# A change to a kernel

A Trainium2 kernel in raw Bass. Each change is traced through the code before it is run; then its result is given, and at the end why.

## The inputs

From the reference program:

~~~python
kernel_name = 'mk_xattn_ffn_d4_seqx_r8_2a48ef'
~~~

The reference program's inputs, by name, type and shape:

~~~text
x: float32 [4, 512, 128]
ctx_1024: float32 [4, 77, 128]
mask_Bx1xSxS2_bk1: bool [4, 1, 512, 77]
mask_BxS2_ik0: int32 [4, 77]
mask_1x1xSxS2_bk0: bool [1, 1, 512, 77]
L0_xattn_Wq: float32 [128, 128]
L0_xattn_bq: float32 [128]
L0_xattn_Wk: float32 [128, 128]
L0_xattn_bk: float32 [128]
L0_xattn_Wv: float32 [128, 128]
L0_xattn_bv: float32 [128]
L0_xattn_Wo: float32 [128, 128]
L0_xattn_bo: float32 [128]
L0_ffn_ln_gamma: float32 [128]
L0_ffn_ln_beta: float32 [128]
L0_ffn_gate_w: float32 [8, 128]
L0_ffn_w1: float32 [8, 256, 128]
L0_ffn_w2: float32 [8, 128, 256]
L1_xattn_q_w: float32 [128, 128]
L1_xattn_q_b: float32 [128]
L1_xattn_k_w: float32 [128, 128]
L1_xattn_k_b: float32 [128]
L1_xattn_v_w: float32 [128, 128]
L1_xattn_v_b: float32 [128]
L1_ffn_Wg: float32 [8, 128, 512]
L1_ffn_Wu: float32 [8, 128, 512]
L1_ffn_Wd: float32 [8, 512, 128]
L2_xattn_Wq: float32 [128, 128]
L2_xattn_Wk: float32 [128, 128]
L2_xattn_Wv: float32 [128, 128]
L2_xattn_Wo: float32 [128, 128]
L2_ffn_w1_shared: float32 [128, 512]
L2_ffn_w2_shared: float32 [512, 128]
L2_ffn_w1_routed: float32 [8, 128, 512]
L2_ffn_w2_routed: float32 [8, 512, 128]
L2_ffn_w_router: float32 [128, 8]
L3_xattn_gamma_media: float32 [128]
L3_xattn_beta_media: float32 [128]
L3_xattn_gamma_lat: float32 [128]
L3_xattn_beta_lat: float32 [128]
L3_xattn_Wq: float32 [128, 1024]
L3_xattn_bq: float32 [1024]
L3_xattn_Wkv: float32 [128, 2048]
L3_xattn_bkv: float32 [2048]
L3_xattn_Wo: float32 [1024, 128]
L3_xattn_bo: float32 [128]
L3_ffn_gate_w: float32 [128, 8]
L3_ffn_w1: float32 [8, 128, 512]
L3_ffn_w3: float32 [8, 128, 512]
L3_ffn_w2: float32 [8, 512, 128]
~~~

## The kernel

This version passes the check below. Parts that the changes do not touch are left out, as marked.

~~~python
import concourse.bass as bass
from concourse import mybir
from contextlib import ExitStack
B, S, D = 4, 512, 128
KC = 77
P = 128
NT = B * S // P
TB = 4
NB = NT // TB
EPS = 1e-5
NE = 8
H, HD = 16, 8
HG = 4
NG = H // HG
GW = HG * KC
# ... lines 16 to 19 left out
KS = 96
NEG = -1e30
LH, LD = 8, 128
# ... lines 23 to 34 left out
def build(nc, x_in, ctx_t, ctx_rows, mask0, mask1, mask2, attn_w, cols, rows, gates,
          f0, f1, f2, f3, xw, xcols, out):
    f32, f32r, bf16 = mybir.dt.float32, mybir.dt.float32r, mybir.dt.bfloat16
    i32, u8 = mybir.dt.int32, mybir.dt.uint8
    ALU = mybir.AluOpType
    ACT = mybir.ActivationFunctionType
    AX = mybir.AxisListType
    stack = ExitStack()
    with stack:
        def sb(name, shape, dt=f32):
            return stack.enter_context(nc.sbuf_tensor(name, shape, dt))
        def sem(name):
            return stack.enter_context(nc.semaphore(name))
        def sems(name, n):
            return [sem(f"{name}{i}") for i in range(n)]
        psum = stack.enter_context(nc.psum_tensor("psum", [P, 8 * 512], f32))
        def bank(n, width=512):
            return psum[:, n * 512:n * 512 + width]
        def bcast(ap, n, at):
            ap = ap.unsqueeze(at)
            return ap.broadcast_to([n if d == at else size for d, size in enumerate(ap.shape)])
# ... lines 56 to 84 left out
        pcols = sb("pcols", [P, 8])
# ... lines 86 to 90 left out
        hm32 = sb("hm32", [KS, HG])
        cmask = sb("cmask", [CH, NCH, NG, HG])
        spreadp = sb("spreadp", [KC, GWP])
        spread = spreadp[:, 0:GW].rearrange("k (h c) -> k h c", h=HG)
        kb = sb("kb", [P, 10 * S], f32r)
        kst = kb[0:KS, 0:B * NG * GW].rearrange("r (b g h k) -> r b g h k", b=B, g=NG, h=HG)
        vx = [sb(f"vx{s}", [CH, NCH, H, VC]) for s in range(2)]
        qh = sb("qh", [P, S], f32r)
        ql = sb("ql", [P, S], f32r)
        maskneg = sb("maskneg", [P, NT + 2 * TB, KC], bf16)
        seen = sb("seen", [P, B])
# ... lines 102 to 110 stand in the diff
                 .rearrange("p (g k) -> p g k", g=NG) for s in range(2)]
        act_out = [sb(f"act_out{s}", [P, 512]) for s in range(2)]
        pT = [sb(f"pT{s}", [CH, NCH * P])[:, :] for s in range(2)] + [act_out[s][0:CH, 0:NCH * P] for s in range(2)]
        oT = [act_out[s][:, 384:512] for s in range(2)]
        rden = sb("rden", [P, H])
# ... lines 116 to 121 left out
        kl = wl[:, 0:3 * B * KC].rearrange("p (l k) -> p l k", l=3)
# ... lines 123 to 125 left out
        combs = [shared[:, s * NT * P:(s + 1) * NT * P] for s in range(3)]
        def qst(l, b):
            if l == 0:
                ap = hhl[0:KS, b % 2 * NG * S:(b % 2 + 1) * NG * S]
            else:
# ... lines 131 to 136 stand in the diff
        gh, gl = ghl[:, :, 0:NE], ghl[:, :, NE:2 * NE]
        betaB = sb("betaB", [P, P])
        gbias = sb("gbias", [P, NE])
# ... lines 140 to 146 stand in the diff
        tri = sb("tri", [P, NE, NE], bf16)
        least = sb("least", [P, NE])
        pairs = [w[:, 0:TB * NE * NE].rearrange("p (t a b) -> p t a b", a=NE, b=NE) for w in (ctxT, med)]
        comb_dram = [nc.dram_tensor(f"comb_dram{n}", [NE, NT * P], f32, kind="Internal").ap() for n in range(3)]
        def combT(b):
            return vrows[KS:KS + NE, b % 2 * S:(b % 2 + 1) * S]
        xc = sb("xc", [P, 3 * LH + 5])
        ab = sb("ab", [P, 4 * LH * P], f32r)
        ah, bh, al, bl = [ab[:, j * LH * P:(j + 1) * LH * P] for j in range(4)]
        qcol = sb("qcol", [P, LH])
        ycol = sb("ycol", [P, 1])
        xwraw = [wraw[:, 0:2048], shared[:, 2048:4096]]
# ... lines 159 to 168 left out
        xprob = [shared[:, s * KW:s * KW + KEYS] for s in range(XS)]
        x_loaded, ctx_loaded, small_loaded = sem("x_loaded"), sem("ctx_loaded"), sem("small_loaded")
        mask_loaded, late_loaded, out_stored, consts = (
            sem("mask_loaded"), sem("late_loaded"), sem("out_stored"), sem("consts"))
        dve_step, pool_step = sem("dve_step"), sem("pool_step")
        mv_ready, rs_ready, xn_ready, r2_ready = sem("mv_ready"), sem("rs_ready"), sem("xn_ready"), sem("r2_ready")
        xT_ps, xh_done, xl_done = sem("xT_ps"), sem("xh_done"), sem("xl_done")
# ... lines 176 to 182 stand in the diff
        vx_ps, vx_ready = sem("vx_ps"), sem("vx_ready")
        s_ready, s_used, p_ready = sem("s_ready"), sem("s_used"), sem("p_ready")
        pt_ready, pt_done, pv_done = sem("pt_ready"), sem("pt_done"), sem("pv_done")
        o_used, ont_ready, ot_done, out_ready, x_upd = (
            sem("o_used"), sem("ont_ready"), sem("ot_done"), sem("out_ready"), sem("x_upd"))
        cmv_ready, med_ready, med_ps, med_f, med_hi, med_lo = (
            sem("cmv_ready"), sem("med_ready"), sem("med_ps"), sem("med_f"), sem("med_hi"), sem("med_lo"))
        lg_ps, lg_used, lsub_ready, rank_ready, lexp_ready, comb_ready, combT_ps, combT_done = (
            sem("lg_ps"), sem("lg_used"), sem("lsub_ready"), sem("rank_ready"), sem("lexp_ready"), sem("comb_ready"),
            sem("combT_ps"), sem("combT_done"))
# ... lines 193 to 196 left out
        xwT_ps, xwT_done, ab_ps, ab_hi, ab_lo, cols_ps, cols_done = (
            sem("xwT_ps"), sem("xwT_done"), sem("ab_ps"), sem("ab_hi"), sem("ab_lo"), sem("cols_ps"),
            sem("cols_done"))
        xg_ready = sem("xg_ready")
        wq_ps, wqh_done, wq_ready = sem("wq_ps"), sem("wqh_done"), sem("wq_ready")
        vo_ps, voh_done, vo_ready = sem("vo_ps"), sem("voh_done"), sem("vo_ready")
        xs_ready, xs_max, x_exp, x_rec, x_norm = (
            sem("xs_ready"), sem("xs_max"), sem("x_exp"), sem("x_rec"), sem("x_norm"))
        xt_ready, xt_hi, xt_lo = sem("xt_ready"), sem("xt_hi"), sem("xt_lo")
        xo_ready, xo_done = sem("xo_ready"), sem("xo_done")
        class Steps:
            def __init__(self, eng, s):
                self.eng, self.sem, self.n = eng, s, 0
            def link(self, ins):
                self.n += 1
# ... lines 212 to 218 stand in the diff
        def experts(name, index, route, w_dram, count, U, nf, gated, func, nth):
            f = Experts()
            f.name, f.index, f.route, f.w, f.E, f.U, f.nf, f.gated, f.func, f.nth = (
                name, index, route, w_dram, count, U, nf, gated, func, nth)
            f.wc = nf * P * (3 if gated else 2)
# ... lines 224 to 237 left out
            f.split, f.whi = sem(f"{name}_split"), sem(f"{name}_whi")
            f.g_ready, f.g_used, f.hh_done = sem(f"{name}_g_ready"), sem(f"{name}_g_used"), sem(f"{name}_hh_done")
            if gated:
                f.u_ready, f.hf_done = sem(f"{name}_u_ready"), sem(f"{name}_hf_done")
            f.h_ready, f.h_used, f.y_used = sem(f"{name}_h_ready"), sem(f"{name}_h_used"), sem(f"{name}_y_used")
# ... lines 243 to 253 left out
        def weights(f, e):
            if f is F3 and e == 0:
                return ab[:, 0:f.wc], ab[:, 2048:2048 + f.wc]
            s = slice(e % f.U * f.wc, (e % f.U + 1) * f.wc)
# ... lines 258 to 261 left out
        def place(plan, k, item):
            plan.setdefault(k, []).append(item)
        def turn_plan(f):
            plan = {}
            for b in range(NB):
# ... lines 267 to 274 stand in the diff
            return plan
        for f in FFNS:
            f.turns = turn_plan(f)
            f.end = f.NK + LAG
            f.left = [item for k in sorted(f.turns) if k >= f.end for item in f.turns[k] if item[0] != "norm"]
        def attention_plan(l):
            f = FFNS[l]
            plan = {}
# ... lines 283 to 301 stand in the diff
        for l in range(3):
            ring = {("v", 0): 0}
            for n in range(NSTEP + 1):
                if n < NSTEP:
                    ring[("s", n)] = len(ring)
                for item in APLAN[l].get(n, []):
                    if item[0] != "stats":
                        ring[item] = len(ring)
            RING.append(ring)
            IN_RING.append({r: item for item, r in ring.items()})
        def ring_bank(l, item):
            return 2 * (RING[l][item] % 2)
        def head_plan(f):
            plan = {}
# ... lines 316 to 325 stand in the diff
                place(plan, 2, ("turn_out", 0))
                place(plan, 3, ("project", 0))
# ... lines 328 to 338 stand in the diff
        def banks_of(f):
            if f is F3:
                return (0, 1), (2, 3, 5), (6, 4)
            q = ring_bank(f.nth, ("x", 2))
            o = 2 - q
            if f.gated:
# ... lines 345 to 348 left out
        def h_bank(f, k):
            return bank(f.h_banks[k % 3] if f.gated else f.g_banks[k % 4])
        def y_bank(f, s):
# ... lines 352 to 358 stand in the diff
            for half in range(1, 2 * NB):
                for t in range(5):
                    u = 4 * half - 3 + min(t, 3)
                    place(plan, 5 * u + (1 if t < 4 else 3), ("v", 5 * half + t))
# ... lines 363 to 372 stand in the diff
        first_x = min(k for k in F2.turns if ("x", 0) in F2.turns[k])
        for j in range(len(WFIRST)):
            place(F2.turns, first_x + 2 + 2 * j, ("first", j))
        def score_tile(n):
            return 4 * (n // 5) + n % 5 if n < SLOTS and n % 5 < 4 else None
        def key_cols(b, t):
            return slice(b * KW + t * P, b * KW + (t + 1) * P) if t < 4 else slice(b * KW + S, b * KW + S + KC)
# ... lines 380 to 387 left out
        def routes_in(eng, f, e, b):
            if e < f.U:
                eng.wait_ge(cb_first[b], 16 * sum(g.U for g in FFNS if g.route is not None and g.route <= f.route))
# ... lines 391 to 394 left out
        def _(sp):
            sp.dma_start(ctxT[:], ctx_t).then_inc(ctx_loaded, 16)
            sp.dma_start(aw[:], attn_w).then_inc(ctx_loaded, 16)
            sp.dma_start(pcols[:], cols).then_inc(small_loaded, 16)
            sp.dma_start(prows[:, 0:2, :], bcast(rows[0:2, :], P, 0)).then_inc(small_loaded, 16)
            sp.dma_start(bo[:], rows[2:3, :].broadcast_to([P, D])).then_inc(small_loaded, 16)
            sp.dma_start(x[:], x_in.rearrange("b (t p) d -> p (b t) d", p=P)).then_inc(x_loaded, 16)
            sp.dma_start(m0u, mask0.rearrange("b o (t p) k -> p (b o t) k", p=P)).then_inc(mask_loaded, 16)
            sp.dma_start(m1i, bcast(mask1, P, 0)).then_inc(mask_loaded, 16)
            sp.dma_start(m2u, mask2.rearrange("b o (t p) k -> p (b o t) k", p=P)).then_inc(mask_loaded, 16)
# ... lines 405 to 407 left out
            sp.dma_start(gw[:], gates.rearrange("p (n e) -> p n e", n=3)).then_inc(late_loaded, 16)
            sp.dma_start(xc[:], xcols).then_inc(late_loaded, 16)
            sp.dma_start(crow, ctx_rows.rearrange("b k d -> k b d")).then_inc(late_loaded, 16)
# ... lines 411 to 417 left out
            def stack_queries(l, b):
                sp.wait_ge(q_ready, B * l + b + 1)
                if l and b == 0:
                    sp.wait_ge(kst_ready, B * (l + 1))
# ... lines 422 to 431 left out
            def load_weights(f, e):
                if e >= f.U:
                    sp.wait_ge(f.split, e - f.U + 1)
                elif f is F0:
                    sp.wait_ge(cols_ps, 1)
# ... lines 437 to 445 left out
            def store_routes(f, b):
                sp.wait_ge(combT_done, NB * f.route + b + 1)
                sp.dma_start(comb_dram[f.route][:, ycols(b)], combT(b)).then_inc(comb_stored[b], 16)
            def spread_routes(f, b):
                sp.wait_ge(comb_stored[b], 16 * (f.route + 1))
# ... lines 451 to 499 left out
        def _(pool):
# ... lines 501 to 570 left out
            def rank_routes(f, b):
                r, c = f.route, tiles(b)
                d, m = pairs
                pool.wait_ge(lsub_ready, NB * r + b + 1)
                lg = logits[:, c, :]
                st.link(g.tensor_tensor(out=d, in0=bcast(lg, NE, 2), in1=bcast(lg, NE, 3), op=ALU.subtract))
                st.link(g.tensor_scalar(d, d, 0.0, 1.0, ALU.is_ge, ALU.mult))
                st.link(g.tensor_tensor(out=d, in0=d, in1=bcast(tri[:], TB, 1), op=ALU.mult))
                st.link(g.tensor_tensor(out=m, in0=d, in1=d.rearrange("p t a b -> p t b a"), op=ALU.subtract))
                st.link(g.tensor_tensor(out=d[:, :, :, 0:4], in0=m[:, :, :, 0:4], in1=m[:, :, :, 4:8], op=ALU.add))
                st.link(g.tensor_tensor(out=m[:, :, :, 0:2], in0=d[:, :, :, 0:2], in1=d[:, :, :, 2:4], op=ALU.add))
                st.link(g.tensor_tensor(out=rank[:, c, :], in0=m[:, :, :, 0], in1=m[:, :, :, 1], op=ALU.add))
                st.link(g.tensor_tensor(out=rank[:, c, :], in0=rank[:, c, :], in1=bcast(least[:], TB, 1), op=ALU.add))
                g.tensor_scalar(rank[:, c, :], rank[:, c, :], 0.0, 1.0, ALU.is_lt, ALU.mult).then_inc(rank_ready, 1)
# ... lines 585 to 592 stand in the diff
                weights_in(pool, f, e)
                if e >= f.U and not (f is F3 and e == 2):
                    pool.wait_ge(f.h_used, f.nf * (f.last_of[e - f.U] + 1))
                elif f is F0:
# ... lines 597 to 599 left out
                elif f is F3:
# ... lines 601 to 626 left out
            for b in range(NB):
                pool.wait_ge(xn_ready, b + 1)
                xb = x[:, tiles(b), :]
                g.tensor_tensor(out=xb, in0=xb, in1=bcast(bo[:], TB, 1), op=ALU.add).then_inc(bo_added, 1)
            context_norm()
            for l in range(3):
                f = FFNS[l]
# ... lines 634 to 647 stand in the diff
                    for b in range(B):
                        mask_keys(l + 1, b)
                for e in range(f.U, f.E):
                    split(f, e)
                for b in range(NB):
                    enter(f.index + 1, b, b)
            for m in range(4 * NU):
# ... lines 655 to 663 stand in the diff
            enter(7, 3, 3)
            rank_routes(F3, 3)
            for e in range(F3.U, F3.E):
                split(F3, e)
        @block.scalar
        def _(act):
            a = nc.scalar
            def normalise(n, b):
                act.wait_ge(rs_ready, NB * n + b + 1)
                for t in range(b * TB, (b + 1) * TB):
                    ins = a.activation(xn[:, t, :], x[:, t, :], ACT.Identity, bias=nmr[:, t:t + 1],
                                       scale=rstd[:, t:t + 1])
                ins.then_inc(xn_ready, 1)
            def x_high(n, b, src):
                act.wait_ge(xT_ps, NB * n + b + 1)
                a.activation(xh[:, xcol(b)], src, ACT.Copy).then_inc(xh_done, 1)
# ... lines 680 to 692 left out
            def route_exp(f, b):
                act.wait_ge(lsub_ready, NB * f.route + b + 1)
                a.activation(lexp[:, tiles(b), :], lsub[:, tiles(b), :], ACT.Exp).then_inc(lexp_ready, 1)
            def route_copy(f, b, src):
                act.wait_ge(combT_ps, NB * f.route + b + 1)
                if b >= 2:
                    act.wait_ge(comb_stored[b - 2], 16 * (f.route + 1))
                elif f.route:
                    act.wait_ge(comb_stored[b + 2], 16 * f.route)
                a.activation(combT(b), src[0:NE, :], ACT.Copy).then_inc(combT_done, 1)
# ... lines 703 to 712 left out
            for l in range(3):
                act.wait_ge(k_free, l + 1)
                a.activation(kh[:, l, :], kf, ACT.Copy).then_inc(kh_done, 1)
                if l == 0:
                    act.wait_ge(ctx_loaded, 32)
                    for i, c in enumerate((0, 4, 7)):
                        ins = a.activation(wqh[:, i * P:(i + 1) * P], aw[:, c * P:(c + 1) * P], ACT.Copy)
                    ins.then_inc(wq_hi, 1)
# ... lines 721 to 732 stand in the diff
                         ).then_inc(cols_done, 1)
            def attention(l):
                f, lo = FFNS[l], (0 if l == 0 else 1)
                def softmax(n):
# ... lines 737 to 739 left out
                    t, g = n // 2, slice(2 * (n % 2), 2 * (n % 2) + 2)
# ... lines 741 to 746 left out
                def copy_oT(t):
                    act.wait_ge(ont_ready, NT * lo + t + 1)
                    if t >= 2:
# ... lines 750 to 756 stand in the diff
                            x_high(2 * l, b, bank(7))
                    for what, b in APLAN[l].get(n - 1, []):
                        if what == "c":
                            route_copy(f, b, bank(ring_bank(l, ("c", b))))
# ... lines 761 to 778 left out
                    if l == 0 and n == 8:
                        act.wait_ge(med_f, 1)
                        a.activation(xh[:].rearrange("p (b k) -> p b k", b=B)[:, :, S:KEYS],
                                     med[:].rearrange("p (b k) -> p b k", b=B), ACT.Copy).then_inc(med_hi, 1)
# ... lines 783 to 838 left out
            def wide_high(item):
                what, k = item
                if what == "q":
# ... lines 842 to 844 left out
                    a.activation(wqx[k % 3], bank(7), ACT.Identity, bias=qcol[:, k % LH:k % LH + 1]).then_inc(wqh_done, 1)
# ... lines 846 to 854 left out
            def wide_result(b):
                act.wait_ge(xo_ready, 5 * LH * (b + 1))
# ... lines 857 to 905 left out
        def _(dve):
# ... lines 907 to 912 left out
            def x_low(n, b, src):
                dve.wait_ge(xh_done, NB * n + b + 1)
                v.tensor_tensor(xl[:, xcol(b)], src, xh[:, xcol(b)].bitcast(f32), ALU.subtract).then_inc(xl_done, 1)
            def x_scale(b):
                dve.wait_ge(xT_ps, NB * 6 + b + 1)
                if b >= 2:
                    dve.wait_ge(xl_done, NB * 6 + b - 1)
                v.tensor_scalar(xg[b % 2], bank(7), xc[:, 3 * LH + 3:3 * LH + 4],
                                xc[:, 3 * LH + 4:3 * LH + 5], ALU.mult, ALU.add).then_inc(xg_ready, 1)
            def add_back(f_nth, b, src):
                dve.wait_ge(yT_ps, NB * f_nth + b + 1)
                xb = x[:, tiles(b), :]
                v.tensor_tensor(xb, xb, src.rearrange("p (t d) -> p t d", d=D), ALU.add).then_inc(x_added, 1)
# ... lines 926 to 940 left out
            def take_logits(f, b, src):
# ... lines 942 to 955 left out
                v.tensor_tensor(lsub[:, c, :], lg, bcast(lmax[:, c], NE, 2), ALU.subtract).then_inc(lsub_ready, 1)
            def weigh_routes(f, b):
# ... lines 958 to 964 left out
                v.tensor_tensor(cb, cb, bcast(wsum[:, c], NE, 2), ALU.mult).then_inc(comb_ready, 1)
# ... lines 966 to 973 left out
            for l, c in enumerate((0, 2, None)):
# ... lines 975 to 984 left out
                v.tensor_tensor(vall[:, l, :].rearrange("k (b d) -> k b d", b=B),
                                bank(2 * l + 1)[0:KC, :].rearrange("k (b d) -> k b d", b=B),
                                bcast(prows[0:KC, l, :], B, 1), ALU.add).then_inc(v_done, 1)
                dve.wait_ge(kh_done, l + 1)
                v.tensor_tensor(kl[:, l, :], kf, kh[:, l, :].bitcast(f32), ALU.subtract).then_inc(kl_done, 1)
                if l == 0:
                    dve.wait_ge(wq_hi, 1)
                    for i, cc in enumerate((0, 4, 7)):
                        ins = v.tensor_tensor(wql[:, i * P:(i + 1) * P], aw[:, cc * P:(cc + 1) * P],
                                              wqh[:, i * P:(i + 1) * P].bitcast(f32), ALU.subtract)
                    ins.then_inc(wq_lo, 1)
                    dve.wait_ge(x_loaded, 16)
                    for b in range(NB):
                        first_stats(b)
# ... lines 999 to 1020 stand in the diff
                    c = slice(r * 512, (r + 1) * 512)
# ... lines 1022 to 1032 stand in the diff
                    dve.wait_ge(vx_ps, B * l + b + 1)
                    if b >= 2:
                        dve.wait_ge(pv_done, 2 * NSTEP * l + 16 * (b - 1))
                    v.tensor_tensor(
                        vx[b % 2][:, :, :, 0:HD].rearrange("r j h d -> r (j h) d"),
                        bank(o)[0:CH, 0:NCH * D].rearrange("r (n d) -> r n d", d=HD),
                        bcast(cmask[:].rearrange("r j g h -> r (j g h)"), HD, 2),
                        ALU.mult).then_inc(vx_ready, 1)
                def shift(n):
# ... lines 1042 to 1050 left out
                    v.tensor_tensor(shifted[t % 2][:, g, :].rearrange("p g (h k) -> p g h k", h=HG),
                                    s4, bcast(top, KC, 3), ALU.subtract).then_inc(s_used, 1)
                def norm(t):
# ... lines 1054 to 1062 left out
                def update(t):
                    if l == 0 and t % TB == 0:
                        dve.wait_ge(bo_added, t // TB + 1)
# ... lines 1066 to 1071 left out
                    v.tensor_tensor(x[:, t, :], x[:, t, :], y, ALU.add).then_inc(x_upd, 1)
                def finish(t):
                    dve.wait_ge(x_upd, NT * l + t + 1)
                    if t % TB == TB - 1:
                        st.link(v.bn_stats(stats[:, t, :], x[:, t, :]))
                        batch_stats(t // TB)
                    else:
                        v.bn_stats(stats[:, t, :], x[:, t, :])
                def left(item):
                    what, b = item
                    if what == "back":
# ... lines 1083 to 1094 stand in the diff
                    if n % 2 and n >= 5:
                        norm((n - 5) // 2)
                    for what, b in APLAN[l].get(n - 1, []):
                        if what == "x":
                            x_low(f.index, b, bank(ring_bank(l, ("x", b))))
# ... lines 1100 to 1105 left out
                    for what, b in APLAN[l].get(n - 1, []):
                        if what == "q":
                            q_low(l, b, bank(ring_bank(l, ("q", b))))
                        elif what == "v":
                            values_low(b, ring_bank(l, ("v", b)))
                        elif what == "l":
                            take_logits(f, b, bank(ring_bank(l, ("l", b))))
                        elif what == "m":
# ... lines 1114 to 1121 stand in the diff
                        for b in range(B):
                            ins = v.bn_stats(cstats[:, b, :], crow[:, b, :])
                        st.link(ins)
# ... lines 1125 to 1136 stand in the diff
                    dve.wait_ge(f.g_used, k + 1)
                    dve.wait_ge(f.u_ready, k + 1)
                    v.tensor_tensor(h_bank(f, k), act_out[k % 2][:], h_bank(f, k), ALU.mult).then_inc(f.hf_done, 1)
                def finish_low(k):
                    dve.wait_ge(f.hh_done, k + 1)
                    v.tensor_tensor(hl[k % 4], h_bank(f, k), hh[k % 4].bitcast(f32), ALU.subtract).then_inc(f.h_ready, 1)
# ... lines 1143 to 1162 left out
                for k in range(f.end + 1):
# ... lines 1164 to 1175 left out
                    for what, b in f.head.get(k, []):
                        if what == "values":
                            update, norm, finish = tail
# ... lines 1179 to 1191 left out
                    for what, b in f.head.get(k - 1, []):
                        if what == "x":
                            x_low(f.index, b, bank(7))
# ... lines 1195 to 1201 stand in the diff
                        result(s)
                    for what, b in f.turns.get(k, []):
                        if what == "back" and k < f.end:
                            add_back(f.nth, b, bank(7))
                        elif what == "x" and f is F2 and k < f.end:
# ... lines 1207 to 1211 left out
            def wide_low(item):
                what, k = item
                if what == "q":
                    dve.wait_ge(wqh_done, k + 1)
                    v.scalar_tensor_tensor(wqxl[k % 3], bank(7), qcol[:, k % LH:k % LH + 1],
                                           wqx[k % 3].bitcast(f32), ALU.add, ALU.subtract).then_inc(wq_ready, 1)
                else:
# ... lines 1219 to 1221 left out
                    v.tensor_tensor(vo[half % 2][1][r, c], bank(7)[r, :], vo[half % 2][0][r, c].bitcast(f32),
                                    ALU.subtract).then_inc(vo_ready, 1)
            def wide():
# ... lines 1225 to 1229 left out
                def inverse(m):
                    dve.wait_ge(x_exp, m + 1)
                    z = slice(m % XS, m % XS + 1)
                    v.reciprocal(xrd[:, z], xsum[:, z]).then_inc(x_rec, 1)
                def turned_low(k):
                    dve.wait_ge(xt_hi, k + 1)
                    r = key_rows(k % 5)
                    v.tensor_tensor(hl[k % 4][r, :], bank(5 + k % 2)[r, :], hh[k % 4][r, :].bitcast(f32),
                                    ALU.subtract).then_inc(xt_lo, 1)
                for n in range(SLOTS + TURN):
# ... lines 1240 to 1253 left out
                    for what, b in WPLAN.get(n, []):
                        if what in ("q", "v"):
                            wide_low((what, b))
                        elif what == "back":
                            add_back(F2.nth, b, bank(7))
                        elif what == "x":
# ... lines 1260 to 1266 stand in the diff
                feed(FFNS[l], attention(l))
            wide()
# ... lines 1269 to 1272 left out
        def _(pe):
            mm = nc.tensor.matmul
# ... lines 1275 to 1283 left out
            def turn_x(n, b, dst):
                pe.wait_ge(xn_ready, NB * n + b + 1)
                for t in range(TB):
                    ins = nc.tensor.transpose(dst[:, t * P:(t + 1) * P], xn[:, b * TB + t, :], ident[:])
                ins.then_inc(xT_ps, 1)
# ... lines 1289 to 1297 left out
            def queries(l, b, dst):
                pe.wait_ge(xl_done, NB * 2 * l + b + 1)
                w = slice(l * P, (l + 1) * P)
                mm3(dst, wqh[:, w], wql[:, w], xh[:, xcol(b)], xl[:, xcol(b)]).then_inc(q_ps, 1)
            def route_logits(f, b, dst):
                pe.wait_ge(xl_done, NB * f.index + b + 1)
# ... lines 1304 to 1310 left out
            def turn_routes(f, b, dst):
                pe.wait_ge(comb_ready, NB * f.route + b + 1)
                for t in range(TB):
                    ins = nc.tensor.transpose(dst[0:NE, t * P:(t + 1) * P], comb[:, b * TB + t, :], ident[:])
                ins.then_inc(combT_ps, 1)
            def logits7(f, b):
                route_logits(f, b, use7(lg_used, NB * f.route + b + 1))
            def routes7(f, b):
                turn_routes(f, b, use7(combT_done, NB * f.route + b + 1))
# ... lines 1320 to 1327 stand in the diff
                    ins.then_inc(xwT_ps, 1)
                pe.wait_ge(xwT_done, 3 * r + 3)
                if r:
                    pe.wait_ge(q_ready, 1)
                for e in range(4):
                    c = slice(e * P, (e + 1) * P)
                    ins = mm(bank(4 + 2 * r)[:, c], xwT[:, c], xwT[:, 512 + e * P:512 + (e + 1) * P],
                             start=True, stop=True)
                ins.then_inc(ab_ps, 1)
                if r == 0:
                    pe.wait_ge(late_loaded, 48)
# ... lines 1339 to 1341 left out
                if r:
                    pe.wait_ge(xl_done, 1)
# ... lines 1344 to 1349 left out
            for l, (ck, cv) in enumerate(((1, 2), (5, 6), (8, 9))):
                mm(bank(2 * l, B * KC), aw[:, ck * P:(ck + 1) * P], ctxT[:], start=True, stop=True).then_inc(k_ps, 1)
                for b in range(B):
                    ins = mm(bank(2 * l + 1)[0:KC, b * D:(b + 1) * D], ctxT[:, b * KC:(b + 1) * KC],
# ... lines 1354 to 1356 left out
            turn_x(0, 0, bank(7))
            pe.wait_ge(wq_lo, 1)
            queries(0, 0, bank(6))
# ... lines 1360 to 1374 stand in the diff
                    r = RING[l][item]
                    if r >= 2:
# ... lines 1377 to 1383 left out
                        elif what == "x":
                            pe.wait_ge(xl_done, NB * f.index + k + 1)
                        elif what == "l":
                            pe.wait_ge(lg_used, NB * f.route + k + 1)
                        elif what == "c":
                            pe.wait_ge(combT_done, NB * f.route + k + 1)
                        else:
                            pe.wait_ge(med_f, 1)
# ... lines 1392 to 1398 left out
                def scores(n):
                    t, b = n // 2, n // 8
                    o = ring(("s", n))
                    if n % 8 == 0:
                        pe.wait_ge(kst_ready, B * l + b + 1)
# ... lines 1404 to 1445 left out
                def project(t):
                    pe.wait_ge(ot_done, NT * lo + t + 1)
                    wo = aw[:, (3 if l == 0 else 10) * P:(4 if l == 0 else 11) * P]
                    mm(bank(7)[:, P:2 * P], oT[t % 2], wo, start=True, stop=True).then_inc(out_ready, 1)
                if l:
                    pe.wait_ge(FFNS[l - 1].h_ready, FFNS[l - 1].NK)
                else:
                    pe.wait_ge(xwT_done, 6)
# ... lines 1454 to 1462 stand in the diff
                            enter7(2 * l, b)
                    if n < NSTEP:
# ... lines 1465 to 1475 left out
                    for what, b in APLAN[l].get(n, []):
# ... lines 1477 to 1480 left out
                        elif what == "x":
                            turn_x(f.index, b, bank(ring(("x", b))))
                        elif what == "l":
                            route_logits(f, b, bank(ring(("l", b))))
                        elif what == "c":
                            turn_routes(f, b, bank(ring(("c", b))))
# ... lines 1487 to 1492 stand in the diff
                            ins.then_inc(med_ps, 1)
                return values, turn_out, project
            def feed(f, tail):
                l = f.nth
                def first_up(k):
                    if f is F3:
# ... lines 1499 to 1505 left out
                    if f.gated:
                        if k == 0:
                            pe.wait_ge(xl_done, NB * f.index + 3)
                        elif k == 2:
                            pe.wait_ge(o_used, NT * (l + 1))
                    elif k == 2:
                        pe.wait_ge(xl_done, NB * f.index + 3)
                    elif k == 3:
                        pe.wait_ge(lg_used, NB * f.route + 3)
# ... lines 1515 to 1524 left out
                def up(k):
# ... lines 1526 to 1528 left out
                    if c == 0:
                        pe.wait_ge(f.split, e + 1)
                        pe.wait_ge(xl_done, NB * f.index + b + 1)
# ... lines 1532 to 1545 left out
                def down(k):
# ... lines 1547 to 1560 left out
                    mm(dst, hi[:, o:o + P], hh[k % 4], start=False, stop=(c == f.nf - 1)).then_inc(f.h_used, 1)
# ... lines 1562 to 1598 left out
            def wide_project(item):
                what, k = item
                if what == "q":
# ... lines 1602 to 1604 left out
                    pe.wait_ge(xl_done, NB * 6 + b + 1)
                    mm3(dst, ah[:, w], al[:, w], xh[:, c], xl[:, c]).then_inc(wq_ps, 1)
                else:
# ... lines 1608 to 1611 left out
                    pe.wait_ge(xl_done, NB * 6 + half // 2 + 1)
                    mm3(dst[key_rows(t), :], xh[:, c], xl[:, c], bh[:, w], bl[:, w]).then_inc(vo_ps, 1)
            def wide_attend(k):
# ... lines 1615 to 1623 left out
                mm3(bank(4), vo[half % 2][0][r, c], vo[half % 2][1][r, c], hh[k % 4][r, :], hl[k % 4][r, :],
                    start=(h == 0 and j == 0), stop=(h == LH - 1 and j == 4)).then_inc(xo_ready, 1)
# ... lines 1626 to 1739 left out
~~~

## The check

Each version is built for the chip and then run in the instruction-level simulator with its race detector on. The run must end, and the outputs must be finite and agree with the reference within bounds. A version can fail by a data race, a semaphore race, a deadlock, NaN or inf, wrong values, a read of memory that it has not written, or a refusal by the build. The simulator fills memory that was never written with NaN and refuses most reads of bytes that still belong to an earlier tile. The race detector takes semaphore waits and drains, with what follows from them, as order. Queue order serves between TensorE's matmuls and transposes, except in the row-tile case below; on another engine it does not order a compute instruction's write after an earlier compute instruction's read, whatever the distance. It also counts as data races, when nothing orders them, two engines on one PSUM bank and 32-partition quadrant, reads included; two matmuls from different row tiles of one tiling mode into one bank and quadrant; and two Pool instructions in which different Q7 cores both read or both write the same 16 partitions, the cores being counted from each operand's start partition. A wait on an engine's compute instruction covers its earlier compute instructions. Most reads of SBUF or PSUM bytes last written under another tensor's name are refused, padding included.

## Change 1, to the kernel above

~~~diff
--- before.py
+++ after.py
@@ -102,9 +102,6 @@
         smax = sb("smax", [P, 2, 2 * HG])
         shared = sb("shared", [P, 3 * NT * P])
         m0u = shared[:, 0:NT * KC // 4].bitcast(u8).rearrange("p (t k) -> p t k", k=KC)
-        m1i = shared[:, 512:512 + B * KC].bitcast(i32).rearrange("p (b k) -> p b k", k=KC)
-        m1f = shared[:, 1024:1024 + B * KC].rearrange("p (b k) -> p b k", k=KC)
-        m2u = shared[:, 1536:1536 + TB * KC // 4].bitcast(u8).rearrange("p (t k) -> p t k", k=KC)
         shifted = [shared[:, s * NG * GW:(s + 1) * NG * GW].rearrange("p (g k) -> p g k", g=NG)
                    for s in range(2)]
         probs = [shared[:, 2 * NG * GW + s * NG * GWP:2 * NG * GW + (s + 1) * NG * GWP]
@@ -131,6 +128,10 @@
                 ap = hhl[0:KS, 0:NG * S] if b % 2 else k3[0:KS, 0:NG * S]
             return ap.rearrange("r (g q) -> r g q", g=NG)
         med = sb("med", [P, B * KC])
+        m1i = med[:].bitcast(i32).rearrange("p (b k) -> p b k", k=KC)
+        m1f = med[:].rearrange("p (b k) -> p b k", k=KC)
+        m2w = sb("m2w", [P, NT * NE])
+        m2u = m2w[:, 0:TB * KC // 4].bitcast(u8).rearrange("p (t k) -> p t k", k=KC)
         gw = sb("gw", [P, 3, NE])
         gwg = sb("gwg", [P, NE])
         ghl = sb("ghl", [P, 3, 2 * NE], f32r)
@@ -140,7 +141,7 @@
         logits = sb("logits", [P, NT, NE])
         lmax = sb("lmax", [P, NT])
         lsub = sb("lsub", [P, NT, NE])
-        lexp = sb("lexp", [P, NT, NE])
+        lexp = m2w[:].rearrange("p (t e) -> p t e", e=NE)
         rank = sb("rank", [P, NT, NE])
         wsum = sb("wsum", [P, NT])
         comb = sb("comb", [P, NT, NE])
@@ -176,7 +177,7 @@
         yT_ps, x_added = sem("yT_ps"), sem("x_added")
         k_ps, k_free, kh_done, kl_done = sem("k_ps"), sem("k_free"), sem("kh_done"), sem("kl_done")
         v_ps, v_done, wq_hi, wq_lo = sem("v_ps"), sem("v_done"), sem("wq_hi"), sem("wq_lo")
-        mask_done, gate_done, gb_done = sem("mask_done"), sem("gate_done"), sem("gb_done")
+        mask_done, gate_done = sem("mask_done"), sem("gate_done")
         k3_in, bo_added, kst_ready = sems("k3_in", 3), sem("bo_added"), sem("kst_ready")
         q_ps, qh_done, q_ready = sem("q_ps"), sem("qh_done"), sem("q_ready")
         qst_in = [[sem(f"qst_in{s}{j}") for j in range(2)] for s in range(2)]
@@ -212,7 +213,7 @@
                 ins.then_inc(self.sem, 1)
                 self.eng.wait_ge(self.sem, self.n)
         SLANTED = {2: [(0, 0), (0, 1), (0, 2), (1, 0), (1, 1), (0, 3), (1, 2), (1, 3)],
-                   3: [(0, 0), (0, 1), (1, 0), (0, 2), (1, 1), (2, 0), (0, 3), (1, 2), (2, 1), (1, 3), (2, 2), (2, 3)]}
+                   3: [(0, 0), (0, 1), (1, 0), (0, 2), (1, 1), (2, 0), (1, 2), (2, 1), (0, 3), (1, 3), (2, 2), (2, 3)]}
         SLANTED_END = {2: SLANTED[2],
                        3: [(0, 0), (0, 1), (1, 0), (2, 0), (0, 2), (1, 1), (2, 1), (0, 3), (1, 2), (2, 2), (1, 3), (2, 3)]}
         weight_loads, route_loads = [0] * 3, [0] * 3
@@ -267,8 +268,8 @@
                 k = end_of(f, b) + (1 if f.gated else 2)
                 place(plan, k, ("back", b))
                 if f is not F3:
-                    place(plan, k + (2 if f.gated else 3), ("norm", b))
-                    k += 3 if f.gated else 4
+                    place(plan, k + 4, ("norm", b))
+                    k += 5
                     place(plan, k, ("x", b))
                     if b == 0 and f is not F2:
                         place(plan, k + (2 if f.gated else 3), ("q", 0))
@@ -283,19 +284,20 @@
             for b in range(B):
                 place(plan, 8 * b + 13, ("stats", b))
                 if b < 3:
-                    place(plan, 8 * b + 15, ("x", b))
+                    place(plan, 8 * b + 16, ("x", b))
                 if f.route is not None and b < 2:
                     place(plan, 8 * b + 18, ("l", b))
-                    place(plan, 8 * b + 22, ("c", b))
+                    place(plan, 8 * b + 23, ("c", b))
                 if b:
-                    place(plan, 8 * b - 7, ("q", b))
+                    place(plan, 8 * b - 7 + (l == 0 and b == 1), ("q", b))
                     place(plan, 8 * b - 5, ("v", b))
             if l == 0:
                 place(plan, 6, ("m", 0))
             return plan
-        LEFT = {1: {0: [("norm", 2)], 1: [("x", 2)], 2: [("back", 3)], 4: [("norm", 3)], 5: [("x", 3)]},
-                2: {0: [("x", 2)], 1: [("back", 3)], 3: [("norm", 3)], 4: [("x", 3)]}}
-        for l in LEFT:
+        LEFT = {0: {0: [("x", 1)], 2: [("x", 2)], 4: [("x", 3)]},
+                1: {0: [("back", 3)], 1: [("norm", 2)], 2: [("x", 2)], 3: [("norm", 3)], 4: [("x", 3)]},
+                2: {0: [("back", 3)], 1: [("norm", 2)], 2: [("x", 2)], 3: [("norm", 3)], 4: [("x", 3)]}}
+        for l in (1, 2):
             assert [i for n in sorted(LEFT[l]) for i in LEFT[l][n] if i[0] != "norm"] == FFNS[l - 1].left, (l, FFNS[l - 1].left)
         APLAN = [attention_plan(l) for l in range(3)]
         RING, IN_RING = [], []
@@ -316,10 +318,10 @@
             if f is F3:
                 place(plan, 1, ("attend", 0))
                 place(plan, 3, ("y", 3))
-                place(plan, 5, ("norm", 3))
-                place(plan, 6, ("x", 3))
-                place(plan, 8, ("l", 3))
-                place(plan, 13, ("c", 3))
+                place(plan, 7, ("norm", 3))
+                place(plan, 8, ("x", 3))
+                place(plan, 10, ("l", 3))
+                place(plan, 17, ("c", 3))
                 return plan
             place(plan, 1, ("values", 0))
             if f.index != 3:
@@ -328,11 +330,11 @@
             if f.route is not None:
                 place(plan, 1, ("l", 2))
                 place(plan, 8, ("c", 2))
-            place(plan, 2 if f.gated else 5, ("norm", 3))
-            place(plan, 4 if f.gated else 7, ("x", 3))
+            place(plan, 4 if f.gated else 8, ("norm", 3))
+            place(plan, 5 if f.gated else 9, ("x", 3))
             if f.route is not None:
-                place(plan, 9, ("l", 3))
-                place(plan, 13, ("c", 3))
+                place(plan, 11, ("l", 3))
+                place(plan, 18, ("c", 3))
             return plan
         for f in FFNS:
             f.head = head_plan(f)
@@ -352,7 +354,7 @@
             return bank(f.y_banks[s % len(f.y_banks)])
         def wide_plan():
             plan = {}
-            for n, item in ((1, ("back", 3)), (4, ("norm", 3)), (5, ("x", 3))):
+            for n, item in ((1, ("back", 3)), (5, ("norm", 3)), (6, ("x", 3))):
                 place(plan, n, item)
             for u in range(NU - 2):
                 place(plan, 5 * u + 4, ("q", u + 2))
@@ -363,10 +365,10 @@
             for b in range(NB - 1):
                 n = 5 * LH * (b + 1) + ATTEND + 1
                 place(plan, n, ("y", b))
-                place(plan, n + 3, ("nnorm", b))
-                place(plan, n + 4, ("nx", b))
-                place(plan, n + 6, ("l", b))
-                place(plan, n + 11, ("c", b))
+                place(plan, n + 4, ("nnorm", b))
+                place(plan, n + 5, ("nx", b))
+                place(plan, n + 7, ("l", b))
+                place(plan, n + 14, ("c", b))
             return plan
         WPLAN = wide_plan()
         WFIRST = [("q", 0)] + [("v", t) for t in range(5)] + [("q", 1)]
@@ -585,8 +587,10 @@
             def mask_keys(l, b):
                 k = k3[0:KS, l * NG * B * KC:(l + 1) * NG * B * KC].bitcast(f32).rearrange(
                     "r (g b k) -> r g b k", g=NG, b=B)[:, :, b, :]
-                g.tensor_tensor(out=kst[:, b], in0=bcast(k, HG, 2), in1=bcast(bcast(hm32[:], NG, 1), KC, 3),
-                                op=ALU.mult).then_inc(kst_ready, 1)
+                for h in (slice(0, NG // 2), slice(NG // 2, NG)):
+                    ins = g.tensor_tensor(out=kst[:, b, h], in0=bcast(k[:, h], HG, 2),
+                                          in1=bcast(bcast(hm32[:], NG // 2, 1), KC, 3), op=ALU.mult)
+                ins.then_inc(kst_ready, 1)
             def split(f, e, parts=1):
                 hi, lo = weights(f, e)
                 slot = e % f.U
@@ -634,14 +638,13 @@
                 for e in range(f.U):
                     split(f, e)
                 for b in range(NB):
+                    if f.route is not None and b == 3:
+                        rank_routes(f, 2)
                     enter(f.index, b, b)
                     if f.route == 0:
                         second_norm(b)
-                    if f.route is not None and b < 2:
+                    if f.route is not None and b != 2:
                         rank_routes(f, b)
-                if f.route is not None:
-                    rank_routes(f, 2)
-                    rank_routes(f, 3)
                 if l < 2:
                     pool.wait_ge(k3_in[l + 1], 16 * 12)
                     pool.wait_ge(s_ready, NSTEP * (l + 1))
@@ -655,9 +658,9 @@
                 z = slice(m % XS, m % XS + 1)
                 pool.wait_ge(x_rec, m + 1)
                 g.tensor_scalar(xprob[m % XS], xprob[m % XS], xrd[:, z], 1.0, ALU.mult, ALU.mult).then_inc(x_norm, 1)
-                if m % 32 == 8 and m > 32:
+                if m % 32 == 6 and m > 32:
                     enter(7, m // 32 - 1, m // 32 - 1)
-                if m % 32 == 13 and m > 32:
+                if m % 32 == 12 and m > 32:
                     rank_routes(F3, m // 32 - 1)
             split(F3, 0)
             split(F3, 1)
@@ -721,12 +724,11 @@
                     normalise(0, 0)
                     x_high(0, 0, bank(7))
             q_high(0, 0, bank(6))
-            for b in range(1, NB):
-                normalise(0, b)
             setup_round(0)
-            for b in range(1, NB):
-                x_high(0, b, bank(b - 1))
+            normalise(0, 1)
             setup_round(1)
+            normalise(0, 2)
+            normalise(0, 3)
             act.wait_ge(cols_ps, 1)
             a.activation(qcol[:], bank(3)[:, 0:LH], ACT.Copy, scale=LD ** -0.5)
             a.activation(ycol[:], bank(3)[:, LH:LH + 1], ACT.Identity, bias=xc[:, 3 * LH:3 * LH + 1]
@@ -750,7 +752,7 @@
                         act.wait_ge(out_ready, NT * lo + t - 1)
                     a.activation(oT[t % 2], bank(7)[:, 0:P], ACT.Copy).then_inc(ot_done, 1)
                 for n in range(NSTEP + 2):
-                    for what, b in LEFT.get(l, {}).get(n, []):
+                    for what, b in LEFT[l].get(n, []):
                         if what == "norm":
                             normalise(2 * l, b)
                         elif what == "x":
@@ -999,22 +1001,7 @@
                     x_low(0, 0, bank(7))
             q_low(0, 0, bank(6))
             dve.wait_ge(mask_loaded, 48)
-            v.tensor_scalar(maskneg[:, 0:NT], m0u, NEG, None, ALU.mult)
-            st.link(v.tensor_scalar(m1f, m1i, 0.0, None, ALU.is_gt))
-            v.tensor_reduce(seen[:], m1f, AX.X, ALU.min)
-            v.tensor_scalar(maskneg[:, NT:NT + TB], m1f, NEG, None, ALU.mult)
-            st.link(v.tensor_scalar(maskneg[:, NT + TB:NT + 2 * TB], m2u, -NEG, NEG, ALU.mult, ALU.add))
-            st.link(v.tensor_scalar(seen[:], seen[:], -1.0, 1.0, ALU.mult, ALU.add))
-            st.link(v.reciprocal(rden[:, 0:B], seen[:]))
-            v.tensor_tensor(seen[:], seen[:], rden[:, 0:B], ALU.mult).then_inc(mask_done, 1)
-            dve.wait_ge(late_loaded, 48)
-            st.link(v.tensor_scalar(gwg[:], gw[:, 0, :], pcols[:, 4:5], None, ALU.mult))
-            v.tensor_copy(gh[:, 0, :], gwg[:])
-            st.link(v.tensor_copy(gh[:, 1:3, :], gw[:, 1:3, :]))
-            v.tensor_tensor(gl[:, 0, :], gwg[:], gh[:, 0, :].bitcast(f32), ALU.subtract)
-            st.link(v.tensor_tensor(gl[:, 1:3, :], gw[:, 1:3, :], gh[:, 1:3, :].bitcast(f32), ALU.subtract))
-            st.link(v.memset(betaB[:], 1.0))
-            v.tensor_scalar(betaB[:], betaB[:], pcols[:, 5:6], None, ALU.mult).then_inc(gate_done, 1)
+            v.tensor_scalar(maskneg[:, 0:NT], m0u, NEG, None, ALU.mult).then_inc(mask_done, 1)
             def products_low(r):
                 for j, (hi, lw) in enumerate(((ah, al), (bh, bl))):
                     dve.wait_ge(ab_hi, 2 * r + j + 1)
@@ -1022,11 +1009,7 @@
                     v.scalar_tensor_tensor(lw[:, c], bank(4 + 2 * r + j), 1.0 if j else LD ** -0.5,
                                            hi[:, c].bitcast(f32), ALU.mult, ALU.subtract).then_inc(ab_lo, 1)
             products_low(0)
-            for b in range(1, NB):
-                x_low(0, b, bank(b - 1))
             products_low(1)
-            dve.wait_ge(cols_done, 1)
-            v.tensor_copy(gbias[:], bank(3)[:, 256:256 + NE]).then_inc(gb_done, 1)
             def attention(l):
                 f, lo = FFNS[l], (0 if l == 0 else 1)
                 def values_low(b, o):
@@ -1083,12 +1066,14 @@
                         add_back(FFNS[l - 1].nth, b, bank(7))
                     elif what == "x":
                         x_low(2 * l, b, bank(7))
+                if l == 0:
+                    dve.wait_ge(cols_ps, 1)
                 for s in range(2):
                     st.link(v.memset(probs[s][:, :, GW:GWP], 0.0))
                 values_low(0, ring_bank(l, ("v", 0)))
                 behind = 5 if l == 1 else 7
                 for n in range(NSTEP + 2):
-                    for item in LEFT.get(l, {}).get(n, []):
+                    for item in LEFT[l].get(n, []):
                         left(item)
                     if n % 2 and n >= 7 and l != 1:
                         update((n - 7) // 2)
@@ -1114,8 +1099,9 @@
                             dve.wait_ge(med_ps, 1)
                             v.tensor_scalar(med[:], bank(ring_bank(l, ("m", 0)), B * KC),
                                             xc[:, 3 * LH + 1:3 * LH + 2], xc[:, 3 * LH + 2:3 * LH + 3],
-                                            ALU.mult, ALU.add).then_inc(med_f, 1)
-                    for what, b in APLAN[l].get(n - 3, []):
+                                            ALU.mult, ALU.add)
+                            v.tensor_copy(gbias[:], bank(ring_bank(l, ("m", 0)))[:, 320:320 + NE]).then_inc(med_f, 1)
+                    for what, b in APLAN[l].get(n - 4, []):
                         if what == "l":
                             weigh_routes(f, b)
                     if l == 0 and n == 2:
@@ -1125,12 +1111,33 @@
                         for b in range(B):
                             ins = v.bn_aggr(cmv[:, b, :], cstats[:, b, :])
                         ins.then_inc(cmv_ready, 1)
+                    if l == 0 and n == 3:
+                        later_masks()
+                    if l == 0 and n == 4:
+                        gate_weights()
                     if l == 0 and n == 9:
                         dve.wait_ge(med_hi, 1)
                         h, o = [w[:].rearrange("p (b k) -> p b k", b=B)[:, :, S:KEYS] for w in (xh, xl)]
                         v.tensor_tensor(o, med[:].rearrange("p (b k) -> p b k", b=B), h.bitcast(f32), ALU.subtract
                                         ).then_inc(med_lo, 1)
                 return update, norm, finish
+            def later_masks():
+                st.link(v.tensor_scalar(m1f, m1i, 0.0, None, ALU.is_gt))
+                v.tensor_reduce(seen[:], m1f, AX.X, ALU.min)
+                v.tensor_scalar(maskneg[:, NT:NT + TB], m1f, NEG, None, ALU.mult)
+                st.link(v.tensor_scalar(maskneg[:, NT + TB:NT + 2 * TB], m2u, -NEG, NEG, ALU.mult, ALU.add))
+                st.link(v.tensor_scalar(seen[:], seen[:], -1.0, 1.0, ALU.mult, ALU.add))
+                st.link(v.reciprocal(rden[:, 0:B], seen[:]))
+                v.tensor_tensor(seen[:], seen[:], rden[:, 0:B], ALU.mult)
+            def gate_weights():
+                dve.wait_ge(late_loaded, 48)
+                st.link(v.tensor_scalar(gwg[:], gw[:, 0, :], pcols[:, 4:5], None, ALU.mult))
+                v.tensor_copy(gh[:, 0, :], gwg[:])
+                st.link(v.tensor_copy(gh[:, 1:3, :], gw[:, 1:3, :]))
+                v.tensor_tensor(gl[:, 0, :], gwg[:], gh[:, 0, :].bitcast(f32), ALU.subtract)
+                st.link(v.tensor_tensor(gl[:, 1:3, :], gw[:, 1:3, :], gh[:, 1:3, :].bitcast(f32), ALU.subtract))
+                st.link(v.memset(betaB[:], 1.0))
+                v.tensor_scalar(betaB[:], betaB[:], pcols[:, 5:6], None, ALU.mult).then_inc(gate_done, 1)
             def feed(f, tail):
                 l = f.nth
                 def low(k):
@@ -1195,7 +1202,7 @@
                     for what, b in f.head.get(k - 1, []):
                         if what == "l":
                             take_logits(f, b, bank(7) if b == 3 else bank(f.g_banks[3]))
-                    for what, b in f.head.get(k - 4, []):
+                    for what, b in f.head.get(k - 6, []):
                         if what == "l":
                             weigh_routes(f, b)
                     for s in f.result_at.get(k, []):
@@ -1260,7 +1267,7 @@
                             x_scale(b)
                         elif what == "y":
                             add_back(WIDE_NTH, b, bank(7))
-                    for what, b in WPLAN.get(n - 4, []):
+                    for what, b in WPLAN.get(n - 6, []):
                         if what == "l":
                             weigh_routes(F3, b)
             for l in range(3):
@@ -1320,8 +1327,6 @@
             def products(r):
                 pe.wait_ge(xw_in[r], 16)
                 for j in range(3):
-                    if r:
-                        pe.wait_ge(xl_done, j + 2)
                     for e in range(4):
                         ins = nc.tensor.transpose(bank(j)[:, e * P:(e + 1) * P],
                                                   xwraw[r][:, e * 512 + j * P:e * 512 + (j + 1) * P], ident[:])
@@ -1360,15 +1365,12 @@
             pe.wait_ge(k_free, 3)
             pe.wait_ge(v_done, 3)
             products(0)
-            for b in range(1, NB):
-                turn_x(0, b, bank(b - 1))
             products(1)
             for e in range(LH):
                 o = (e % 4) * 512 + 3 * P
-                mm(bank(3)[:, LH:LH + 1], xwraw[e // 4][:, o:o + P], xc[:, 2 * LH + e:2 * LH + e + 1],
-                   start=(e == 0), stop=(e == LH - 1))
-            pe.wait_ge(gate_done, 1)
-            mm(bank(3)[:, 256:256 + NE], betaB[:], gw[:, 0, :], start=True, stop=True).then_inc(cols_ps, 1)
+                ins = mm(bank(3)[:, LH:LH + 1], xwraw[e // 4][:, o:o + P], xc[:, 2 * LH + e:2 * LH + e + 1],
+                         start=(e == 0), stop=(e == LH - 1))
+            ins.then_inc(cols_ps, 1)
             def attention(l):
                 f, lo = FFNS[l], (0 if l == 0 else 1)
                 def ring(item):
@@ -1454,9 +1456,9 @@
                 spread_values(0)
                 if l == 0:
                     pe.wait_ge(mask_done, 1)
-                    pe.wait_ge(gb_done, 1)
+                    pe.wait_ge(cols_done, 1)
                 for n in range(NSTEP + 2):
-                    for what, b in LEFT.get(l, {}).get(n, []):
+                    for what, b in LEFT[l].get(n, []):
                         if what == "back":
                             turn_back(FFNS[l - 1], b)
                         elif what == "x":
@@ -1487,6 +1489,8 @@
                         elif what == "m":
                             o = ring(("m", 0))
                             pe.wait_ge(med_ready, 1)
+                            pe.wait_ge(gate_done, 1)
+                            mm(bank(o)[:, 320:320 + NE], betaB[:], gw[:, 0, :], start=True, stop=True)
                             for c in range(B):
                                 ins = nc.tensor.transpose(bank(o)[:, c * KC:(c + 1) * KC], crow[:, c, :],
                                                           ident[0:KC, 0:KC])
~~~

### Trace

1. Hunks in order.
 - `m1i`, `m1f`, `m2u` leave `shared`. The first two become views of `med`, the third of the new `m2w`, which also becomes `lexp`.
 - Semaphore `gb_done` goes.
 - `SLANTED[3]` moves (0,3) from index 6 to index 8.
 - Turn plan: norm at +4, x at +5.
 - Attention plan: x at 8b+16, c at 8b+23, q(1) of layer 0 at n=2.
 - `LEFT` gains layer 0; layers 1 and 2 are reordered.
 - Head and wide plans shift norm, x, l, c; `weigh_routes` lags grow to 4 and 6.
 - `mask_keys` becomes two Pool instructions; rank and enter are reordered on Pool.
 - ACT normalises blocks 2 and 3 after `setup_round(1)`.
 - DVE mask and gate work moves to n=3 and n=4.
 - The gate-bias matmul moves from bank 3 into the "m" ring bank, columns 320:328; `cols_ps` moves to the last ycol matmul.

2. Space and names. `lexp` was 16·8·4 = 512 bytes and `m2w` is 512 bytes, so the sum is unchanged. `m2u` needs 4·77/4 = 77 of 128 words. `med` has 308 words and `m1i` fills all 308. The DMAs write under the names `med` and `m2w`, and `dve.wait_ge(mask_loaded, 48)` precedes the reads. No read crosses tensor names.

3. Does the in-place `tensor_scalar(m1f, m1i, ...)` hurt? Both views have the same start, shape and 4-byte size, so each element replaces itself. The Trainium skill's overlap hazard is for shifted (partial) overlap only. Closed.

4. Is `med` overwritten too early? `later_masks` reads it at n=3, and "m" at 6 is consumed at DVE n=7. Between them lie the three links after the `m1f` reads and those of `gate_weights`. The last `seen` multiply reads `rden[:, 0:B]`, and `norm(0)` first writes at n=5; the first link of `gate_weights` at n=4 covers that read. `lexp` is written by ACT after `lsub_ready`, which DVE raises long after n=3. Closed.

5. `mask_done` now covers only `maskneg[:, 0:NT]`. Layer 0 uses tiles 0 to 15 by the name's layout. Layers 1 and 2 on PE come behind DVE results later than n=3, such as h_ready of the previous FFN. Closed.

6. `shared`. `probs` begins at word 2·1232 = 2464, inside `xwraw[1]` (2048 to 4096). PE's last read there is the ycol matmul that raises `cols_ps`, and DVE adds `dve.wait_ge(cols_ps, 1)` before the memsets and the first shift. `m0u` is read before the linked memsets. Closed.

7. Bank 3 and the removed `gb_done`. ACT reads bank 3 for `qcol` and `ycol`, and PE waits `cols_done` before the score loop. DVE no longer copies the gate bias out of bank 3. Nothing in the printed lines still names `gb_done`.

8. The gate matmul in the "m" bank. PE waits `gate_done`, raised at DVE n=4, while "m" is PE n=6, so no cycle shows. A start there clears bits of the bank, and the four transposes are single writes to columns 0:308, so nothing accumulates across them. Both operands start at row 0. `med_ps` follows all five. DVE copies 320:328 to `gbias` and raises `med_f` on that copy, which also covers the `med` write. Links precede the first `take_logits` at n=19. Closed.

9. Layer-0 x blocks through bank 7. Block 0's use ends at xl_done 1, which `products(1)` waits for. Removed `xl_done, j + 2` guarded banks 0 to 2 against x copies that no longer occur; `xwT_done, 3` guards them for products(0). Block 3 enters at n=4, and DVE's `x_low(0, 3)` at n=4 stands before `norm(0)` at n=5, which feeds the first use of the O transpose in bank 7. q(1) at PE n=2 waits xl_done 2, raised at DVE n=0. No cycle.

10. Does `normalise(0, 2)` after `setup_round(1)` starve Pool? It needs PE products(1), which needs q_ready 1 and xl_done 1, both from block 0. No dependence on blocks 2 or 3 appears.

11. `LEFT[1]`: the assert covers back and x only. Could norm(2) run both in turns and in LEFT? The assert needs x(2) after back(3). A tie would place x(2) first, so x(2) lies at least one later, and norm(2), one before x(2), is at or past `f.end`. It runs once. `end_of` is left out, so the assert itself and F2's x(2) staying below its end cannot be computed.

12. Ring at the end of a routed layer. Before: s30, c1, s31, x2. Now: s30, s31, c1 (n=31), x2 (n=32). All loops reach n=33, so x2 is consumed at 33. c1 now holds the bank pair opposite x2, where an ungated FFN's first ups land. Is the ACT `route_copy` at trip 32 ordered before up(0)? The gated path waits xl_done+3, but routed FFNs are ungated since `f.g_banks[3]` is indexed.

13. Step 12 continued. For l != 1, DVE's `update(13)` at n=33 needs out_ready of project(13), and PE's project waits `ot_done` from ACT's `copy_oT(13)`, whose inputs come from `norm(13)` at n=31. That copy belongs to trip 31, before the `route_copy` of trip 32, but printed route copies stand early in a trip, so the `p_ready` wait in PE's last turns likely covers `route_copy`. The call order and `first_up` are partly left out; a residual risk of a bank race stays.

14. Routes. Head l(3) at 11 gives weigh at 17 and c(3) at 18; l(2) at 1 gives weigh at 7, c at 8. Layer l(0) at 18 gives weigh at 22, c at 23. Each c follows its weigh. (0,3) at index 8 instead of 6 gives the later c(3) more room before block 3's results. Pool's rank(2) before enter(3) needs only logits of block 2, at DVE k=2; norm(3) is at k=8. No cycle.

15. Wide part. Pool enters at m=38, slot 47, blocking m=39 until y at slot 41+ATTEND. The loop runs SLOTS+TURN and the last attend is at head k=1, so ATTEND is close to TURN, and turns by then stand near slot 42, below 48. Rank at m=44 (slot 55) waits for logits near slot 49+ATTEND, again ahead of need. Closed as far as printed.

16. `mask_keys`: two halves of g, shapes [KS, 2, HG, KC] on each operand, same start partition, disjoint writes; the increment on the second half covers both.

17. Weighing. No printed line yields a certain fault. The riskiest access is the first up onto c1's bank, closed only probably by PE's `p_ready` wait in its last turns; next is plan arithmetic over left-out `end_of`. The forecast is a pass, with a PSUM race as the main alternative.

Verdict before the run: it passes the check (chance of passing: 71 in 100).

### Result

The version passed the check. It also gave the right result on a Trainium2 chip.

## Why change 1 passed

A near version failed with a data race:

~~~text
RaceCondition: Single-core race (core 0)
WRITE(shared) without proper synchronization with prior op READ(shared) which is PE instruction #78, but this WRITE is only synchronized with PE instructions through #70.
Prior Instruction I-11847 :  PE Matmult out=[dt.float32@psum_set+1544:[[4096, 128], [1, 1]]] in=[dt.float32@xc_set+23:[[29, 128], [1, 1]], dt.float32@shared_set+3968:[[6144, 128], [1, 128]]] start_tensor_calc=False stop_tensor_calc=True tile_size=(128, 128) tile_position=(0, 0)  update:S[cols_ps]++1
Current Instruction I-6851 : DVE Memset wait:S[dve_step]>=5 out=[dt.float32@shared_set+4008:[[6144, 128], [309, 4]]] mode=Const constant=0  update:S[dve_step]++1
~~~

From that version to this one:

~~~diff
--- before.py
+++ after.py
@@ -267,9 +267,8 @@
             for b in range(NB):
                 k = end_of(f, b) + (1 if f.gated else 2)
-                gap = 3 if f.gated else 4
                 place(plan, k, ("back", b))
                 if f is not F3:
-                    place(plan, k + gap, ("norm", b))
-                    k += gap + 1
+                    place(plan, k + 4, ("norm", b))
+                    k += 5
                     place(plan, k, ("x", b))
                     if b == 0 and f is not F2:
@@ -298,5 +297,5 @@
         LEFT = {0: {0: [("x", 1)], 2: [("x", 2)], 4: [("x", 3)]},
                 1: {0: [("back", 3)], 1: [("norm", 2)], 2: [("x", 2)], 3: [("norm", 3)], 4: [("x", 3)]},
-                2: {0: [("norm", 2)], 1: [("x", 2)], 2: [("back", 3)], 4: [("norm", 3)], 5: [("x", 3)]}}
+                2: {0: [("back", 3)], 1: [("norm", 2)], 2: [("x", 2)], 3: [("norm", 3)], 4: [("x", 3)]}}
         for l in (1, 2):
             assert [i for n in sorted(LEFT[l]) for i in LEFT[l][n] if i[0] != "norm"] == FFNS[l - 1].left, (l, FFNS[l - 1].left)
@@ -1068,4 +1067,6 @@
                     elif what == "x":
                         x_low(2 * l, b, bank(7))
+                if l == 0:
+                    dve.wait_ge(cols_ps, 1)
                 for s in range(2):
                     st.link(v.memset(probs[s][:, :, GW:GWP], 0.0))
~~~

The place that could most easily have broken is `shared`. The change drops the x copies that used banks 0 to 2 between the two product rounds, moves the later-mask and gate work to n=3 and n=4, and moves the `gbias` copy to the "m" item at n=7. With that copy's move DVE loses `dve.wait_ge(cols_done, 1)`, which stood before it and so ordered DVE after the PE matmuls that read `xwraw[1]`, that is `shared[:, 2048:4096]`.

`probs` starts at word 2·4·308 = 2464 of `shared`, so its padding memsets write inside that range. The added `dve.wait_ge(cols_ps, 1)` under `if l == 0:` restores the order, since `cols_ps` is now raised by the last ycol matmul, and a wait on an engine's compute instruction covers its earlier compute instructions.

The near version lacks that wait. Its message names exactly this pair: a PE matmul that reads `shared_set+3968` for 128 columns and updates `cols_ps`, and a DVE memset at `shared_set+4008` with steps of 309, which is the padding memset of the second `probs` buffer (2464 + 1236 + 308 = 4008). DVE was ordered only through PE instruction #70, the read is #78. The rule comes from the check, and the message shows it for this pair: a write after another engine's read needs order from semaphore waits or drains, with what follows from them.

The trace in hindsight. The forecast was right. Step 6 decided it: it found the overlap of `probs` with `xwraw[1]` and the `cols_ps` wait. Its offset 2464 and range 2048 to 4096 recount correctly.

No step that the forecast rests on is proved false by the printed lines. Step 5 is borne out by a printed line: for a later layer PE's `attention` has `pe.wait_ge(FFNS[l - 1].h_ready, FFNS[l - 1].NK)`, and DVE raises `h_ready` in `feed`, after `later_masks`. PE's `pe.wait_ge(gate_done, 1)` is an earlier one, since `gate_weights` follows `later_masks` on DVE. Step 12's "routed FFNs are ungated" is too wide: `F3` is routed, and none of its printed bank tuples has the four banks that the ungated `f.g_banks[k % 4]` needs. The step uses the claim only for the FFNs of the attention layers.

Steps 11, 12, 13 and 15 rested on left-out lines, and "likely covers" in step 13 and "close to TURN" in step 15 are guesses. The pass settles, for the simulator, the doubt about the c1 bank race, the `LEFT` assert and the wide-part order; the reported chip run gave the right result.

To carry over. When a change moves or removes work that carried a cross-engine wait, list the later writes on that engine that reuse the same buffer, and check that each still waits for the other engine's last read of those words.
